# A change to a kernel

A Trainium2 kernel in raw Bass. Each change is traced through the code before it is run; then its result is given, and at the end why.

## The inputs

From the reference program:

~~~python
kernel_name = 'mk_prb_d2_jaxref_r8_26be14'
~~~

The reference program's inputs, by name, type and shape:

~~~text
L0_attn_x: float32 [32, 256, 128]
L0_attn_Wq: float32 [128, 128]
L0_attn_bq: float32 [128]
L0_attn_Wk: float32 [128, 128]
L0_attn_bk: float32 [128]
L0_attn_Wv: float32 [128, 128]
L0_attn_bv: float32 [128]
L0_attn_Wo: float32 [128, 128]
L0_attn_bo: float32 [128]
L0_ffn_gate_w: float32 [8, 128]
L0_ffn_wg: float32 [8, 128, 176]
L0_ffn_wu: float32 [8, 128, 176]
L0_ffn_wd: float32 [8, 176, 128]
L0_ffn_swg: float32 [128, 352]
L0_ffn_swu: float32 [128, 352]
L0_ffn_swd: float32 [352, 128]
L1_attn_Wq: float32 [128, 128]
L1_attn_bq: float32 [128]
L1_attn_Wk: float32 [128, 128]
L1_attn_bk: float32 [128]
L1_attn_Wv: float32 [128, 128]
L1_attn_bv: float32 [128]
L1_attn_Wu: float32 [128, 128]
L1_attn_bu: float32 [128]
L1_attn_Wo: float32 [128, 128]
L1_attn_bo: float32 [128]
L1_attn_scale: float32 [128]
L1_ffn_w_router: float32 [8, 128]
L1_ffn_w1: float32 [8, 128, 512]
L1_ffn_b1: float32 [8, 512]
L1_ffn_w2: float32 [8, 512, 128]
L1_ffn_b2: float32 [8, 128]
~~~

## The kernel

This version passes the check below. Parts that the changes do not touch are left out, as marked.

~~~python
import itertools
from contextlib import ExitStack
import concourse.bass as bass
import numpy as np
from concourse import mybir
from concourse.alu_op_type import AluOpType as ALU
F32 = mybir.dt.float32
I32 = mybir.dt.int32
BF16 = mybir.dt.bfloat16
F32R = mybir.dt.float32r
ACT = mybir.ActivationFunctionType
AX = mybir.AxisListType.X
P = 128
B, S, C = 32, 256, 128
TOK = B * S
NT = TOK // P
GT = 4
NG = NT // GT
ST = 16
NS = NT // ST
# ... lines 21 to 32 stand in the diff
NPAD = E + NDUMMY
H0, D0 = 16, 8
H1, D1 = 8, 16
# ... lines 36 to 38 left out
F0P = 192
F0T = F0 - P
FS = 352
FSC = [(0, 128), (128, 128), (256, 96)]
F1 = 512
NC1 = F1 // P
W0COLS = 2 * F0P + 2 * C
W1COLS = F1 + NC1 * C + NC1 + C
# ... lines 47 to 69 left out
         {2: (0, 0, 6), 3: (0, 6, 12), 4: (0, 12, 17), 5: (0, 17, 22), 6: (0, 22, 27), 7: (0, 27, 32), **LATER_SENDS})
LEAD = 2
STEPS0 = NG + LEAD + 2
# ... lines 73 to 91 stand in the diff
    return sum(len(g) for s, g in LOGITS.items() if s < step)
def ranks_before(layer, step):
    return sum(s < step for s in RANKS[layer])
# ... lines 95 to 115 left out
def constants():
    p = np.arange(P)
    blocks = {
# ... lines 119 to 123 left out
        "head_of_32": (p[:, None] // D1) % HEADS32 == np.arange(HEADS32)[None, :],
        "row": p[:, None] == np.arange(2)[None, :],
        "first": np.broadcast_to(E - np.arange(E), (P, E)),
        "regions": np.broadcast_to(np.arange(E) * REGION, (P, E)),
        "number": p[:, None],
        "twice": 2 * (np.arange(NT)[None, :] * P + p[:, None]),
    }
    at, cols = {}, 0
    for name, block in blocks.items():
        at[name] = (cols, block.shape[1])
# ... lines 134 to 140 stand in the diff
        self.e, self.sem, self.n = engine, sem, 0
    def __call__(self, ins):
# ... lines 143 to 145 left out
def build(nc, t, out):
    const_np, at = constants()
    with ExitStack() as ctx:
        pe, dve, act, pool, sp = nc.tensor, nc.vector, nc.scalar, nc.gpsimd, nc.sync
        def sb(name, shape, dt=F32):
            return ctx.enter_context(nc.sbuf_tensor(name, shape, dt))
        def sem(name):
            return ctx.enter_context(nc.semaphore(name))
        sent = nc.dram_tensor("sent", (DUMMY + NDUMMY * SLOTS, ROW), F32, kind="Internal").ap()
# ... lines 155 to 161 stand in the diff
        w_shared = sb("w_shared", [P, 2 * FS + 3 * C])
        gates = sb("gates", [P, 2, C])
        cols = sb("cols", [P, 2])
        bo1 = sb("bo1", [P, C])
        ones_bf = sb("ones_bf", [P, P], BF16)
        ones = sb("ones", [P, P])
# ... lines 168 to 170 left out
        bias = sb("bias", [P, 7 * C], F32R)
# ... lines 172 to 179 left out
        score, m1, m2, less, tmp, place, tmp2 = (sb(f"route{i}", [P, ST, E]) for i in range(7))
        logit = [sb(f"logit{i}", [P, ST, E]) for i in range(2)]
        choice_bf = sb("choice_bf", [P, ST, E], BF16)
        best, second, z, p1, p2, den, e2, sl, sl2 = (sb(f"gatev{i}", [P, ST]) for i in range(9))
        slot_i = [sb(f"slot{k}", [P, NS, ST], I32) for k in range(K)]
        scan = [sb(f"scan{i}", [P, 8 + ST, E]) for i in range(2)]
        ends = sb("ends", [P, NG + 1, E])
        tiles_i = sb("tiles_i", [P, NG + 1, E], I32)
        tiles_f = sb("tiles_f", [P, NG + 1, E])
        before = [sb(f"before{i}", [P, NG, 8 + E]) for i in range(2)]
# ... lines 190 to 202 stand in the diff
            return consts[:, a:a + n]
        ident = const("ident")
        wo1s = w_attn1[:, 4 * C:5 * C]
        ARENA = 98 * 1024
        arena = nc.sbuf_base
        arena += -arena % 64
        fence = sb("arena", [P, (ARENA + 64) // 4])
        def plan_of(prefix):
            at_byte = [arena]
# ... lines 212 to 218 left out
        a0 = plan_of("a0")
        rows = [[a0(f"rows{i}", [P, ST, ROW]) for i in range(NS)]]
        q0 = [a0(f"q{i}", [P, 512]) for i in range(2)]
        q0e = a0("qe", [P, 512])
        k0 = [a0(f"k{i}", [P, 512]) for i in range(2)]
        k0e = a0("ke", [P, 512])
        v0 = [a0(f"v{i}", [P, 512]) for i in range(2)]
        kvT0 = [a0(f"kvT{i}", [P, 2 * P]) for i in range(2)]
# ... lines 227 to 244 stand in the diff
        ktok1 = a1("ktok", [P, 2 * P])
# ... lines 246 to 266 stand in the diff
        const_dma, weight_dma, out_dma = sem("const_dma"), sem("weight_dma"), sem("out_dma")
        dummy_dma, padding_dma, tails_dma = sem("dummy_dma"), sem("padding_dma"), sem("tails_dma")
# ... lines 269 to 275 left out
        table_made, table_done = sem("table_made"), sem("table_done")
        send_dma = [sem(f"send_dma{i}") for i in range(NS)]
# ... lines 278 to 282 left out
        in_dma = [sem(f"in_dma{i}") for i in range(NIN)]
        stage_dma = [sem(f"stage_dma{i}") for i in range(NSTAGE)]
        ret_dma = [sem(f"ret_dma{i}") for i in range(NOUT)]
        w_hi_here, w_lo_here, x_hi_here, x_lo_here = sem("w_hi_here"), sem("w_lo_here"), sem("x_hi_here"), sem("x_lo_here")
        xt_done, up_done, act_done, hid_ready = sem("xt_done"), sem("up_done"), sem("act_done"), sem("hid_ready")
        down_done, side_ready, out_ready = sem("down_done"), sem("side_ready"), sem("out_ready")
# ... lines 289 to 297 left out
        SEND16 = 16 * ST * K
# ... lines 299 to 301 left out
        by_token = back[0:TRASH, :].rearrange("(s p k) c -> p s (k c)", p=P, k=K)
        def Xg(g):
            return X[:, GT * g:GT * g + GT, :]
        def xTg(g):
            return xT[:, GT * g:GT * g + GT, :]
        def flat(ap):
# ... lines 308 to 316 stand in the diff
                engine.wait_ge(x_joined, n - NJOIN + 1)
            engine.dma_start(joined[n % NJOIN][:].rearrange("p s k c -> p s (k c)"), by_token[:, GT * g:GT * (g + 1), :]).then_inc(joined_dma[n % NJOIN], 16)
        def sync_program():
            def load_x(g):
                sp.dma_start(Xg(g), x_in[:, GT * g:GT * (g + 1), :]).then_inc(x_dma[g], 16)
            for g in range(GPS):
                load_x(g)
            sp.wait_ge(const_dma, NCONST * 16)
            for g in range(GPS, 6):
                load_x(g)
            sp.wait_ge(weight_dma, NWEIGHT * 16)
            for g in range(6, NG):
                load_x(g)
            sp.wait_ge(pads_made, 1)
            sp.dma_start(sent[DUMMY:DUMMY + NDUMMY * SLOTS, :].rearrange("(n p) c -> p n c", p=P),
                         pads[:, 0:NDUMMY, :, :].rearrange("p n s c -> p (n s) c")).then_inc(dummy_dma, 16)
            sp.wait_ge(pads_made, 2)
            sp.dma_start(padding.rearrange("(n p) c -> p n c", p=P),
                         pads[:].rearrange("p n s c -> p (n s) c")).then_inc(padding_dma, 16)
            for layer in range(2):
                sp.wait_ge(planned, layer + 1)
# ... lines 338 to 345 stand in the diff
                sp.wait_ge(dummy_dma, 16)
# ... lines 347 to 362 stand in the diff
                        load_results(sp, g)
        def tensor_program():
            def transposes(layer, g, b):
                i = layer * NG + g
                pe.wait_ge(rows_ready, i + 1)
                for j in range(GT):
                    m = pe.transpose(bank[b][:, j * P:(j + 1) * P], rows[layer][g // GPS][:, (g % GPS) * GT + j, 0:C], ident)
                m.then_inc(tr_done, 1)
            def logits(layer, groups, b):
                pe.wait_ge(xT_ready, layer * NG + groups[-1] + 1)
                for i, (g, j) in enumerate(itertools.product(groups, range(GT))):
                    m = pe.matmul(bank[b][:, E * i:E * i + C], xTg(g)[:, j, :], gates[:, layer, :], start=True, stop=True)
                m.then_inc(logits_done, len(groups))
            def ranks(layer, s, b):
                pe.wait_ge(chosen, layer * NS + s + 1)
                pe.matmul(bank[b][:, 0:ST * E], before_bf[:], flat(choice_bf[:]), start=True, stop=True)
# ... lines 379 to 385 stand in the diff
            def bias_by_feature(b, a):
                pe.matmul(bank[b], bias[:, a:a + C], ones_r[:], start=True, stop=False)
            def queries0(g):
# ... lines 389 to 397 left out
                pe.matmul(bank[0], w_attn0[:, 0:C], flat(xTg(g)), start=True, stop=True).then_inc(q0_done, 1)
# ... lines 399 to 422 left out
            def shared_gate(g, c, b=3):
                c0, n = FSC[c]
# ... lines 425 to 436 left out
                pe.matmul(bank[b + 2 * c % 3][0:n, :], w_shared[:, c0:c0 + n], flat(xTg(g)), start=True, stop=True).then_inc(sg_done, 1)
            def shared_up(g, c, b=3):
                c0, n = FSC[c]
# ... lines 440 to 442 left out
                pe.matmul(bank[b + (2 * c + 1) % 3][0:n, :], w_shared[:, FS + c0:FS + c0 + n], flat(xTg(g)), start=True, stop=True).then_inc(su_done, 1)
# ... lines 444 to 518 left out
                    mixing0(e)
                    output0(e)
            def rows_to_columns(layer, n, b):
# ... lines 522 to 536 stand in the diff
            def up0(n):
                b = 3 * (n % 2)
                pe.wait_ge(w_lo_here, n + 1)
# ... lines 540 to 544 left out
                product(bank[b + 1], n, F0P + 64).then_inc(up_done, 1)
                product(bank[b + 2], n, P).then_inc(up_done, 1)
            def down0(n):
                if n >= 1:
                    pe.wait_ge(out_ready, n)
                if n in LATE:
                    pe.wait_ge(x_late, shared_order(LATE[n]) - NG + len(LATE) + 1)
                pe.wait_ge(hid_ready, 2 * n + 2)
# ... lines 553 to 559 stand in the diff
                if c == 0:
                    pe.wait_ge(w_lo_here, i + 1)
                    pe.wait_ge(x_lo_here, i + 1)
                if n >= 1:
                    pe.wait_ge(act_done, 2 * NTILES + NC1 * (n - 1) + c + 1)
                product(bank[c], i, c * P).then_inc(up_done, 1)
            def down1(n):
                i = NTILES + n
                b = 5 + n % 2
                if n >= 2:
                    pe.wait_ge(out_ready, i - 1)
                pe.wait_ge(act_done, 2 * NTILES + NC1 * n + NC1)
# ... lines 572 to 578 stand in the diff
                pe.wait_ge(sh_ready, 3 * shared_order(LATE[n]) + 3)
                for i in range(GT):
                    for c in range(3):
# ... lines 582 to 585 left out
            def next_layer(n):
                if n in EX_COLUMNS or n in (EX_LOGITS, EX_RANKS):
# ... lines 588 to 594 left out
            def next_layer_read(n):
                if n in EX_COLUMNS:
                    pe.wait_ge(xT_ready, NG + EX_COLUMNS[n] + 1)
# ... lines 598 to 623 left out
            def q_of(g):
# ... lines 625 to 629 left out
                pe.matmul(bank[0], w_attn1[:, 0:C], flat(xTg(g)), start=False, stop=True).then_inc(q1_done, 1)
            def k_of(g):
# ... lines 632 to 635 left out
                pe.matmul(bank[1], w_attn1[:, C:2 * C], flat(xTg(g)), start=False, stop=True).then_inc(k1_done, 1)
# ... lines 637 to 642 left out
            def u_of(g):
                pe.wait_ge(k1_ready, g + 1)
                bias_by_feature(1, 6 * C)
                pe.matmul(bank[1], w_attn1[:, 3 * C:4 * C], flat(xTg(g)), start=False, stop=True).then_inc(u1_done, 1)
# ... lines 647 to 661 left out
            def energies(e, s):
                i = 2 * e + s
                if i == 0:
                    pe.wait_ge(ranks_read, NS + 1)
# ... lines 666 to 676 left out
            def from_state(e):
                if e >= 1:
                    pe.wait_ge(sq_ready, e)
                pe.wait_ge(ranks_read, NS + ranks_before(1, e + LEAD + 2))
# ... lines 681 to 708 left out
            pe.wait_ge(out_ready, NTILES)
# ... lines 710 to 771 left out
        def vector_program():
# ... lines 773 to 794 left out
            def first_choice(layer, s):
                L, first = logit[s % 2][:], rows[layer][s][:, :, FIRST]
# ... lines 797 to 799 left out
                own(dve.tensor_tensor(tmp[:], tmp[:], over_j(const("first")), ALU.mult))
                own(dve.tensor_reduce(first, tmp[:], AX, ALU.max))
            def without_first(layer, s):
                L, first = logit[s % 2][:], rows[layer][s][:, :, FIRST]
                own(dve.tensor_tensor(m1[:], tmp[:], over_e(first), ALU.is_equal))
                dve.tensor_tensor(score[:], L, over_e(best[:]), ALU.subtract).then_inc(shifted, 1)
# ... lines 806 to 809 left out
                own(dve.tensor_tensor(tmp[:], tmp[:], over_j(const("first")), ALU.mult))
# ... lines 811 to 813 left out
            def read_ranks(layer, s):
                old = ends[:, GPS * s, :]
                b = ranks_bank(layer, [n for n, other in RANKS[layer].items() if other == s][0])
                dve.wait_ge(ranks_done, layer * NS + s + 1)
                own(dve.tensor_copy(scan[0][:, 8:, :], blocks(bank[b][:, ST * E:2 * ST * E], E)))
                dve.tensor_tensor(place[:], blocks(bank[b][:, 0:ST * E], E), over_j(old), ALU.add).then_inc(ranks_read, 1)
                own(dve.tensor_tensor(scan[1][:, 8:, :], scan[0][:, 8:, :], scan[0][:, 7:7 + ST, :], ALU.add))
                own(dve.tensor_tensor(scan[0][:, 8:, :], scan[1][:, 8:, :], scan[1][:, 6:6 + ST, :], ALU.add))
            def scan_ranks(layer, s):
# ... lines 823 to 825 left out
                dve.wait_ge(ranks_read, layer * NS + s + 1)
# ... lines 827 to 836 left out
            def probabilities(layer, s):
                dve.wait_ge(exps_here, layer * NS + s + 1)
# ... lines 839 to 843 left out
            def row_gates(layer, s):
# ... lines 845 to 848 left out
                dve.tensor_tensor(rows[layer][s][:, :, GATE + 1], p2[:], sl2[:], ALU.mult).then_inc(placed, 1)
            def order_of_tiles(layer, s):
                regions = const("regions").unsqueeze(1)
                number = const("number")
                end, begin, mine, part = place[:], less[:], tmp[:], tmp2[:]
# ... lines 854 to 865 left out
                dve.scalar_tensor_tensor(begin, begin, float(SLOTS), regions.to_broadcast([P, NG, E]), ALU.mult, ALU.add)
                own(dve.tensor_scalar(past[:, 1:], flat(end), number, None, ALU.is_le))
                own(dve.tensor_tensor(flat(mine), past[:, 0:NG * E], past[:, 1:], ALU.subtract))
                own(dve.tensor_tensor(part, mine, begin, ALU.mult))
                own(dve.tensor_reduce(tile_of[:, 0:1], flat(part), AX, ALU.add))
                own(dve.tensor_tensor(part, mine, const("first").unsqueeze(1).to_broadcast([P, NG, E]), ALU.mult))
                own(dve.tensor_reduce(tile_of[:, 1:2], flat(part), AX, ALU.add))
                own(dve.tensor_scalar(tile_of[:, 2:3], end[:, NG - 1, E - 1:E], -float(SLOTS), float(DUMMY), ALU.mult, ALU.add))
                own(dve.scalar_tensor_tensor(tile_of[:, 0:1], past[:, NG * E:], tile_of[:, 2:3], tile_of[:, 0:1], ALU.mult, ALU.add))
                own(dve.scalar_tensor_tensor(tile_of[:, 0:1], number, float(SLOTS), tile_of[:, 0:1], ALU.mult, ALU.add))
# ... lines 876 to 888 stand in the diff
            def route(layer, step, slot):
                s, names = ROUTE[layer].get(step, NO_ROUTE)
# ... lines 891 to 893 left out
            dve.memset(ones[:], 1.0)
# ... lines 895 to 900 left out
            def constants_once():
                dve.wait_ge(const_dma, NCONST * 16)
                dve.tensor_copy(before_bf[:], const("before"))
# ... lines 904 to 910 left out
                dve.scalar_tensor_tensor(bias[:], bias[:].bitcast(F32), const("row")[:, 0:1], bias_raw[:], ALU.mult, ALU.add).then_inc(consts_made, 1)
# ... lines 912 to 920 left out
            def keys0(g, h):
                src = blocks(bank[1 + h], 2 * C)
# ... lines 923 to 927 left out
                dve.scalar_tensor_tensor(kk, src[:, :, 0:C], 1.0, ke, ALU.add, ALU.max).then_inc(k0_ready, 1)
            def state0(e):
# ... lines 930 to 932 left out
                dve.tensor_tensor(blocks(kvT0[e % 2][:]), blocks(bank[6][:, 0:2 * P]),
                                  const("heads0").unsqueeze(1).to_broadcast([P, 2, P]), ALU.mult).then_inc(kvT0_ready, 1)
# ... lines 935 to 948 left out
            def add_output0(e):
                dve.wait_ge(y0_done, e + 1)
                dve.tensor_tensor(flat(Xg(e)), flat(Xg(e)), bank[7], ALU.add).then_inc(x_att, 1)
# ... lines 952 to 981 left out
                route(0, step, 3)
            def split_weights(layer, n):
# ... lines 984 to 1006 stand in the diff
                up = bank[b + 1][0:P, :] if c == 0 else bank[b + 2][64:64 + F0T, :]
                dve.wait_ge(act_done, 2 * n + c + 1)
# ... lines 1009 to 1011 left out
                dve.tensor_tensor(hid[n % 2][c][0:k, :], gate_s[c][0:k, :], up, ALU.mult).then_inc(hid_ready, 1)
            def weigh(layer, n, b):
                i = layer * NTILES + n
# ... lines 1015 to 1028 stand in the diff
                dve.wait_ge(joined_dma[n % NJOIN], 16 * (n // NJOIN + 1))
                own(dve.tensor_tensor(Xg(g), Xg(g), j[:, :, 0, :], ALU.add))
                dve.tensor_tensor(Xg(g), Xg(g), j[:, :, 1, :], ALU.add).then_inc(x_joined, 1)
            for i in range(2):
                m = dve.memset(hid[i][1][:], 0.0)
            own(m)
            def late_hidden(g, c, b):
                n = FSC[c][1]
                shared_gated(g, c, late_s, b)
                if g > min(LATE.values()):
                    dve.wait_ge(late_done, g - min(LATE.values()))
                dve.tensor_tensor(late_h[c][0:n, :], late_s[c][0:n, :], bank[b + (2 * c + 1) % 3][0:n, :], ALU.mult).then_inc(sh_ready, 1)
# ... lines 1041 to 1091 left out
            def state1(g):
                dve.wait_ge(state1_done, g + 1)
                dve.tensor_tensor(blocks(kv1[g % 2][:]), blocks(bank[2][:, 0:2 * P]),
                                  const("heads1").unsqueeze(1).to_broadcast([P, 2, P]), ALU.mult).then_inc(kv1_ready, 1)
            def mask_energies(e, s):
# ... lines 1097 to 1100 left out
                dve.tensor_tensor(blocks(en1[0][i % 2][:]), blocks(pair[2][:]),
                                  const("causal").unsqueeze(1).to_broadcast([P, 8, P]), ALU.mult).then_inc(en_dve, 1)
# ... lines 1103 to 1172 left out
        def scalar_program():
            own = Chain(act, act_own)
            for dst, src in ((consts[:], t["consts"]), (pad_addresses[:], t["pad_addresses"]), (gates[:], t["gates"]),
                             (cols[:], t["cols"]), (bias_raw[:], t["bias"])):
                act.dma_start(dst, src).then_inc(const_dma, 16)
            for dst, src in ((w_attn0[:], t["w_attn0"]), (w_attn1[:], t["w_attn1"]), (w_shared[:], t["w_shared"]), (bo1[:], t["bo1"])):
                act.dma_start(dst, src).then_inc(weight_dma, 16)
# ... lines 1180 to 1186 left out
            def columns(layer, g, b):
                act.wait_ge(tr_done, layer * NG + g + 1)
                act.activation(flat(xTg(g)), bank[b], ACT.Copy).then_inc(xT_ready, 1)
            def keep_logits(layer, step):
# ... lines 1191 to 1193 left out
                if layer * NS + s >= 2:
                    act.wait_ge(chosen, layer * NS + s - 1)
                act.activation(logit[s % 2][:, a:a + n, :], blocks(bank[b][:, 0:E * n], E), ACT.Copy).then_inc(logits_here, len(groups))
# ... lines 1197 to 1202 left out
            def exponentials(layer, s):
                act.wait_ge(shifted, layer * NS + s + 1)
# ... lines 1205 to 1211 left out
            def keys0(g, h):
                src = blocks(bank[1 + h], 2 * C)
# ... lines 1214 to 1221 left out
                act.activation(vv, src[:, :, C:2 * C], ACT.Copy).then_inc(v0_ready, 1)
            def mixing0(e):
# ... lines 1224 to 1226 left out
                act.activation(mix0[e % 2][:], bank[6][:, 2 * P:4 * P], ACT.Copy).then_inc(mix0_ready, 1)
# ... lines 1228 to 1235 left out
            for step in range(STEPS0):
# ... lines 1237 to 1260 left out
                if new:
                    for k, n in enumerate(COLUMNS.get(step, ())):
# ... lines 1263 to 1266 left out
                if any("b" in n for n in names):
                    exponentials(0, s)
# ... lines 1269 to 1278 stand in the diff
                act.activation(x_hi[i % 2][:], bank[b], ACT.Copy).then_inc(x_hi_here, 1)
            def silu(n, c):
# ... lines 1281 to 1285 left out
                act.activation(gate_s[c][0:k, :], bank[b + 2 * c][0:k, :], ACT.Silu).then_inc(act_done, 1)
            def gelu(n, c):
                i = NTILES + n
                b1 = F1 + NC1 * C + c
# ... lines 1290 to 1296 stand in the diff
                if n + 1 < NTILES:
                    split_weights(0, n + 1)
                    split_rows(0, n + 1, 6)
                if n in LATE:
                    for c in range(3):
                        shared_tanh(LATE[n], c, late_s, 3 * (n % 2))
                silu(n, 0)
                silu(n, 1)
                if n in EX_JOIN:
                    results_back(act, last_tile(EX_JOIN[n]))
# ... lines 1307 to 1333 left out
            def keys_by_token(g):
# ... lines 1335 to 1337 left out
                act.activation(ktok1[:], bank[2][:, 0:2 * P], ACT.Copy).then_inc(ktok_ready, 1)
            def copy_energies(e, s):
# ... lines 1340 to 1343 left out
                act.activation(en1[1][i % 2][:], pair[3][:], ACT.Copy, scale=0.5).then_inc(en_copied, 1)
# ... lines 1345 to 1399 left out
        def pool_program():
# ... lines 1401 to 1411 left out
            def send(layer, s, a, b):
                if a == 0:
                    pool.wait_ge(placed, layer * NS + s + 1)
                for jk in range(a, b):
                    j, k = jk // K, jk % K
                    pool.indirect_dma_start(out=sent, out_offset=bass.IndirectOffsetOnAxis(ap=slot_i[k][:, s, j:j + 1], axis=0),
                                            in_=rows[layer][s][:, j, :], in_offset=None).then_inc(send_dma[s], 16)
            for step in range(STEPS0):
# ... lines 1420 to 1424 left out
                if step == 0:
                    pool.wait_ge(const_dma, NCONST * 16)
                    pool.tensor_copy(pads[:, 0:NDUMMY, :, TOK2], pad_addresses[:, E:NPAD, :]).then_inc(pads_made, 1)
                if step == 2:
                    pool.wait_ge(dummy_dma, 16)
                    pool.tensor_copy(pads[:, :, :, TOK2], pad_addresses[:, 0:E, :]).then_inc(pads_made, 1)
                if sends:
                    send(0, sends[0], (sends[1] + sends[2]) // 2, sends[2])
            def give_back(layer, n):
# ... lines 1434 to 1441 stand in the diff
                if n in EX_RSTD:
                    inverse_deviation(1, EX_RSTD[n], GPS)
# ... lines 1444 to 1477 left out
def kernel(**inputs):
# ... lines 1479 to 1483 left out
    def padded_rows(a, n):
        return np.concatenate([a, np.zeros((*a.shape[:-2], n - a.shape[-2], a.shape[-1]), a.dtype)], axis=-2)
    wd = padded_rows(i["L0_ffn_wd"], 2 * P)
    wu = i["L0_ffn_wu"]
    experts0 = np.concatenate([padded(i["L0_ffn_wg"], F0P), padded(wu[:, :, P:], 64), wu[:, :, 0:P], wd[:, 0:P], wd[:, P:2 * P]], axis=2)
    w2 = i["L1_ffn_w2"].reshape(E, NC1, P, C).transpose(0, 2, 1, 3).reshape(E, P, NC1 * C)
    b1 = i["L1_ffn_b1"].reshape(E, NC1, P).transpose(0, 2, 1)
    b2 = np.broadcast_to(i["L1_ffn_b2"][:, None, :], (E, P, C))
    experts1 = np.concatenate([i["L1_ffn_w1"], w2, b1, b2], axis=2)
    swd = padded_rows(i["L0_ffn_swd"], 3 * P)
    bias = np.concatenate([i[f"L0_attn_b{n}"] for n in "kvo"] + [i[f"L1_attn_b{n}"] for n in "qkvu"])[None, :]
# ... lines 1495 to 1501 stand in the diff
        "w_attn0": np.concatenate([i[f"L0_attn_W{n}"].T for n in "qkvo"], axis=1),
        "w_attn1": np.concatenate([i[f"L1_attn_W{n}"].T for n in "qkvuo"], axis=1),
        "w_shared": np.concatenate([i["L0_ffn_swg"], i["L0_ffn_swu"], swd[0:P], swd[P:2 * P], swd[2 * P:3 * P]], axis=1),
        "bo1": np.broadcast_to(i["L1_attn_bo"][None, :], (P, C)),
# ... lines 1506 to 1518 left out
~~~

## The check

Each version is built for the chip and then run in the instruction-level simulator with its race detector on. The run must end, and the outputs must be finite and agree with the reference within bounds. A version can fail by a data race, a semaphore race, a deadlock, NaN or inf, wrong values, a read of memory that it has not written, or a refusal by the build. The simulator fills memory that was never written with NaN and refuses most reads of bytes that still belong to an earlier tile.

## Change 1, to the kernel above

~~~diff
--- before.py
+++ after.py
@@ -21,12 +21,14 @@
 GPS = ST // GT
 E = 8
 K = 2
-SLOTS = 512
-SUB = SLOTS // P
-NTILES = (K * TOK - E) // SLOTS + E
+SLOTS = 256
+HALF = SLOTS // P
+SUB = 2 * HALF
+NHALVES = (K * TOK - E) // SLOTS + E
+NTILES = (NHALVES + 1) // 2
 REGION = TOK + SLOTS
 DUMMY = E * REGION
-NDUMMY = NTILES - K * TOK // SLOTS
+NDUMMY = 2 * NTILES - K * TOK // SLOTS
 ROW = C + 4
 TOK2, FIRST, GATE = C, C + 1, C + 2
 TRASH = K * TOK
@@ -73,19 +75,19 @@
 STEPS1 = NG + LEAD + 3
 NSTAGE, NIN, NOUT, NJOIN, NSIDE = 4, 4, 4, 3, 6
 LATE = {6: 8, 13: 9, 20: 10, 27: 11}
-EX_JOIN = {2 * g + 15: g for g in range(11)}
-EX_STATS = {2 * g + 17: g for g in range(8)}
-EX_RSTD = {22: 0, 30: 4}
-EX_SHIFT = {29: (0, 1, 2, 3), 37: (4, 5, 6, 7)}
-EX_ROWS = {30 + g: g for g in range(4)}
-EX_COLUMNS = {31 + g: g for g in range(4)}
-EX_LOGITS, EX_EXPS, EX_RANKS = 35, 37, 38
-EX_ROUTE = {36: "ab", 37: "c", 38: "de", 39: "fgh"}
-LAST_JOIN = {2 * g + 12: g for g in range(14)}
-LAST_ADD = {2 * g + 14: g for g in range(13)}
-LAST_STORE = {2 * g + 16: g for g in range(12)}
+EX_JOIN = {2 * g + 12: g for g in range(11)}
+EX_STATS = {2 * g + 14: g for g in range(8)}
+EX_RSTD = {19: 0, 27: 4}
+EX_SHIFT = {26: (0, 1, 2, 3), 34: (4, 5, 6, 7)}
+EX_ROWS = {27 + g: g for g in range(4)}
+EX_COLUMNS = {28 + g: g for g in range(4)}
+EX_LOGITS, EX_EXPS, EX_RANKS = 32, 34, 35
+EX_ROUTE = {33: "ab", 34: "c", 35: "de", 36: "fgh"}
+LAST_JOIN = {2 * g + 9: g for g in range(14)}
+LAST_ADD = {2 * g + 11: g for g in range(13)}
+LAST_STORE = {2 * g + 13: g for g in range(12)}
 def last_tile(g):
-    return min(2 * g + 8, NTILES - 1)
+    return min(2 * g + 5, NTILES - 1)
 def columns_before(step):
     return sum(len(g) for s, g in COLUMNS.items() if s < step)
 def logits_before(step):
@@ -134,7 +136,7 @@
         cols += block.shape[1]
     return np.concatenate([b.astype(np.float32) for b in blocks.values()], axis=1), at
 def padding_addresses():
-    n = np.arange(NPAD * SUB).reshape(1, NPAD, SUB)
+    n = np.arange(NPAD * HALF).reshape(1, NPAD, HALF)
     return (TRASH + 2 * (n * P + np.arange(P).reshape(P, 1, 1))).astype(np.float32)
 class Chain:
     def __init__(self, engine, sem):
@@ -155,7 +157,9 @@
         padding = nc.dram_tensor("padding", (E * SLOTS, ROW), F32, kind="Internal").ap()
         back = nc.dram_tensor("back", (TRASH + 2 * NPAD * SLOTS, C), F32, kind="Internal").ap()
         X = sb("X", [P, NT, C])
-        xT = sb("xT", [P, NT, P])
+        xT_at = nc.sbuf_base + -nc.sbuf_base % 64
+        xT = nc.alloc_sbuf_tensor_at("xT", [P, NT, P], F32, offset=xT_at)
+        place_of_xT = sb("place_of_xT", [P, NT * P + 16])
         consts = sb("consts", [P, const_np.shape[1]])
         w_attn0 = sb("w_attn0", [P, 4 * C])
         w_attn1 = sb("w_attn1", [P, 5 * C])
@@ -190,13 +194,13 @@
         tiles_sum = sb("tiles_sum", [P, NG])
         past = sb("past", [P, 1 + NG * E])
         tile_of = sb("tile_of", [P, 3])
-        spread = sb("spread", [P, 2, 64])
-        tile_first = [sb(f"tile_first{n}", [P, NTILES]) for n in range(2)]
-        table_i = [sb(f"table_i{n}", [P, 2, NTILES], I32) for n in range(2)]
+        spread = sb("spread", [P, 2, 80])
+        tile_first = [sb(f"tile_first{n}", [P, 2 * NTILES]) for n in range(2)]
+        table_i = [sb(f"table_i{n}", [P, 2, 2 * NTILES], I32) for n in range(2)]
         starts_i = [sb(f"starts_i{n}", [P, E], I32) for n in range(2)]
         rms = sb("rms", [P, 2, 4, GT])
-        gate_t = [sb(f"gate_t{i}", [P, 3, SUB]) for i in range(NSIDE)]
-        address = [sb(f"address{i}", [P, SUB], I32) for i in range(NSIDE)]
+        gate_t = [sb(f"gate_t{i}", [P, 6, 2, HALF]) for i in range(NSIDE)]
+        address = [sb(f"address{i}", [P, 2, HALF], I32) for i in range(NSIDE)]
         v_heads = [sb(f"v_heads{i}", [P, HEADS32, GT, C]) for i in range(2)]
         def const(name):
             a, n = at[name]
@@ -227,18 +231,17 @@
         mix0 = [a0(f"mix{i}", [P, 2 * C]) for i in range(2)]
         sh_s = [a0(f"sh_s{i}", [P, 512]) for i in range(3)]
         sh_h = [[a0(f"sh_h{i}{c}", [P, 512]) for c in range(3)] for i in range(2)]
-        pads = a0("pads", [P, E, SUB, ROW])
+        pads = a0("pads", [P, E, HALF, ROW])
         bias_raw = a0("bias_raw", [P, 7 * C])
-        pad_addresses = a0("pad_addresses", [P, NPAD, SUB])
+        pad_addresses = a0("pad_addresses", [P, NPAD, HALF])
         a1 = plan_of("a1")
         rows1 = [a1(f"rows{i}", [P, ST, ROW]) for i in range(1, NS)]
-        a1("gap", [P, NSTAGE * 1160 + NIN * SUB * ROW - (NS - 1) * ST * ROW])
-        rows.append([a1("rows0", [P, ST, ROW])] + rows1)
+        k1 = a1("k", [P, 512])
+        a1("gap", [P, NSTAGE * 2 * W0COLS + NIN * SUB * ROW - (NS - 1) * ST * ROW - 512])
         sq1 = a1("sq", [P, 512])
         uo1 = [a1(f"uo{i}", [P, 512]) for i in range(2)]
         u1 = [a1(f"u{1 - i}", [P, 512]) for i in range(2)][::-1]
         q1 = [a1(f"q{i}", [P, 512]) for i in range(2)]
-        k1 = a1("k", [P, 512])
         e1 = [a1(f"e{i}", [P, 512]) for i in range(2)]
         kh1 = [[a1(f"kh{i}{s}", [P, 512]) for s in range(HEADS32)] for i in range(2)]
         th1 = [a1(f"th{i}", [P, 512]) for i in range(2)]
@@ -246,21 +249,24 @@
         kv1 = [a1(f"kv{i}", [P, 2 * P]) for i in range(2)]
         en1 = [[a1(f"en{half}{i}", [P, 1024]) for i in range(2)] for half in range(2)]
         ex = plan_of("ex")
-        stage = [ex(f"stage{i}", [P, max(W0COLS, W1COLS)]) for i in range(NSTAGE)]
+        stage0 = [ex(f"stage{i}", [P, 2, W0COLS]) for i in range(NSTAGE)]
         tile_in = [ex(f"tile_in{i}", [P, SUB, ROW]) for i in range(NIN)]
-        ex("rows0", [P, ST, ROW])
         tile_out = [ex(f"tile_out{i}", [P, SUB, C]) for i in range(NOUT)]
-        w_hi = [ex(f"w_hi{i}", [P, 512], F32R) for i in range(2)]
-        w_lo = [ex(f"w_lo{i}", [P, 512], F32R) for i in range(2)]
+        w_hi = [ex(f"w_hi{i}", [P, 2, 512], F32R) for i in range(2)]
         x_hi = [ex(f"x_hi{i}", [P, 512], F32R) for i in range(2)]
         x_lo = [ex(f"x_lo{i}", [P, 512], F32R) for i in range(2)]
         hid = [[ex(f"hid{i}{c}", [P, 512]) for c in range(NC1)] for i in range(2)]
         gate_s = [ex(f"gate_s{i}", [P, 512]) for i in range(2)]
         late_h = [hid[0][2], hid[0][3], hid[1][2]]
-        late_s = [ex(f"late_s{i}", [P, 512]) for i in range(3)]
-        b2o = ex("b2o", [P, C])
-        ex("gap", [P, C])
+        late_s = [hid[1][3]] + [ex(f"late_s{i}", [P, 512]) for i in range(2)]
+        b2o = ex("b2o", [P, 2, C])
         joined = [ex(f"joined{i}", [P, GT, K, C]) for i in range(NJOIN)]
+        rows.append([ex("rows0", [P, ST, ROW])] + rows1)
+        stage_at = ([arena + i * 8 * W0COLS for i in range(NSTAGE)], [xT_at + i * 20 * P * 4 for i in range(3)] + [arena])
+        stage1 = [nc.alloc_sbuf_tensor_at(f"ex_stage1{i}", [P, 2, W1COLS], F32, offset=a) for i, a in enumerate(stage_at[1])]
+        stage = (stage0, stage1)
+        w_lo = [[nc.alloc_sbuf_tensor_at(f"ex_w_lo{layer}{i}", [P, 2, (W0COLS, W1COLS)[layer]], F32R, offset=a)
+                 for i, a in enumerate(places)] for layer, places in enumerate(stage_at)]
         pair = [ctx.enter_context(nc.psum_tensor(f"pair{i}", [P, 1024], F32)) for i in range(4)]
         bank = [pair[i // 2][:, 512 * (i % 2):512 * (i % 2 + 1)] for i in range(8)]
         x_dma = [sem(f"x_dma{g}") for g in range(NG)]
@@ -308,9 +314,13 @@
             return ap.rearrange("p a b -> p (a b)")
         def blocks(ap, b=P):
             return ap.rearrange("p (a b) -> p a b", b=b)
+        def returns(i):
+            return HALF if i % NTILES == NTILES - 1 and NHALVES % 2 else SUB
+        def returned(i):
+            return 16 * sum(returns(j) for j in range(i % NOUT, i + 1, NOUT))
         def results_back(engine, i):
             for j in range(i - NOUT + 1, i + 1):
-                engine.wait_ge(ret_dma[j % NOUT], 16 * SUB * (j // NOUT + 1))
+                engine.wait_ge(ret_dma[j % NOUT], returned(j))
         def load_results(engine, n):
             layer, g = n // NG, n % NG
             if n >= NJOIN:
@@ -338,8 +348,8 @@
                 sp.wait_ge(padding_dma, 16)
                 for e in range(E):
                     r = sp.value_load(starts_i[layer][0:1, e:e + 1], min_val=0, max_val=DUMMY - SLOTS)
-                    sp.dma_start(sent[bass.ds(r, SLOTS), :].rearrange("(s p) c -> p s c", p=P),
-                                 padding[e * SLOTS:(e + 1) * SLOTS, :].rearrange("(s p) c -> p s c", p=P)).then_inc(tails_dma, 16)
+                    sp.dma_start(sent[bass.ds(r, SLOTS), :].rearrange("(p s) c -> p s c", p=P),
+                                 padding[e * SLOTS:(e + 1) * SLOTS, :].rearrange("(p s) c -> p s c", p=P)).then_inc(tails_dma, 16)
                 for s in range(NS):
                     sp.wait_ge(send_dma[s], SEND16 * (layer + 1))
                 sp.wait_ge(tails_dma, 16 * E * (layer + 1))
@@ -347,16 +357,19 @@
                 ncols = (W0COLS, W1COLS)[layer]
                 for n in range(NTILES):
                     i = layer * NTILES + n
-                    e = sp.value_load(table_i[layer][0:1, 0, n:n + 1], min_val=0, max_val=E - 1)
-                    first = sp.value_load(table_i[layer][0:1, 1, n:n + 1], min_val=0, max_val=DUMMY + (NDUMMY - 1) * SLOTS)
                     if i - NIN >= 0:
                         sp.wait_ge(xt_done, i - NIN + 1)
                         sp.wait_ge(side_ready, i - NIN + 1)
-                    sp.dma_start(tile_in[i % NIN][:], sent[bass.ds(first, SLOTS), :].rearrange("(s p) c -> p s c", p=P)).then_inc(in_dma[i % NIN], 16)
+                    for h in range(2):
+                        first = sp.value_load(table_i[layer][0:1, 1, 2 * n + h:2 * n + h + 1], min_val=0, max_val=DUMMY + (NDUMMY - 1) * SLOTS)
+                        sp.dma_start(tile_in[i % NIN][:, HALF * h:HALF * (h + 1), :],
+                                     sent[bass.ds(first, SLOTS), :].rearrange("(p s) c -> p s c", p=P)).then_inc(in_dma[i % NIN], 16)
                     if i - NSTAGE >= 0:
                         sp.wait_ge(out_ready, i - NSTAGE + 1)
-                    sp.dma_start(stage[i % NSTAGE][:, 0:ncols],
-                                 t[f"experts{layer}"][bass.ds(e, 1), :, :].rearrange("a p n -> p (a n)")).then_inc(stage_dma[i % NSTAGE], 16)
+                    for h in range(2):
+                        e = sp.value_load(table_i[layer][0:1, 0, 2 * n + h:2 * n + h + 1], min_val=0, max_val=E - 1)
+                        sp.dma_start(stage[layer][i % NSTAGE][:, h, 0:ncols],
+                                     t[f"experts{layer}"][bass.ds(e, 1), :, :].rearrange("a p n -> p (a n)")).then_inc(stage_dma[i % NSTAGE], 16)
                 if layer == 0:
                     for g in range(len(EX_JOIN), NG):
                         results_back(sp, last_tile(g))
@@ -379,7 +392,7 @@
                 pe.matmul(bank[b][:, ST * E:2 * ST * E], ones_bf[:], flat(choice_bf[:]), start=True, stop=True).then_inc(ranks_done, 1)
             def tile_table(layer, b):
                 pe.wait_ge(table_made, layer + 1)
-                pe.matmul(bank[b][:, 0:P], ones[:], flat(spread[:]), start=True, stop=True).then_inc(table_done, 1)
+                pe.matmul(bank[b][:, 0:160], ones[:], flat(spread[:]), start=True, stop=True).then_inc(table_done, 1)
             def bias_by_token(b, a, n):
                 pe.matmul(blocks(bank[b], n), ones_r[:, 0:P], bias[:, a:a + n].unsqueeze(1).to_broadcast([P, 512 // n, n]),
                           start=True, stop=False, skip_group_check=True)
@@ -522,15 +535,18 @@
                 i = layer * NTILES + n
                 if n >= 1:
                     pe.wait_ge(x_lo_here, i)
-                pe.wait_ge(in_dma[i % NIN], 16 * (i // NIN + 1))
+                pe.wait_ge(in_dma[i % NIN], 32 * (i // NIN + 1))
                 for s in range(SUB):
                     m = pe.transpose(bank[b][:, s * P:(s + 1) * P], tile_in[i % NIN][:, s, 0:C], ident)
                 m.then_inc(xt_done, 1)
             def product(o, i, c0):
-                wh, wl = w_hi[i % 2][:, c0:c0 + P], w_lo[i % 2][:, c0:c0 + P]
-                pe.matmul(o, wh, x_hi[i % 2][:], start=True, stop=False)
-                pe.matmul(o, wh, x_lo[i % 2][:], start=False, stop=False)
-                return pe.matmul(o, wl, x_hi[i % 2][:], start=False, stop=True)
+                for h in range(2):
+                    wh, wl = w_hi[i % 2][:, h, c0:c0 + P], w_lo[i // NTILES][i % NSTAGE][:, h, c0:c0 + P]
+                    of_half = slice(SLOTS * h, SLOTS * (h + 1))
+                    pe.matmul(o[:, of_half], wh, x_hi[i % 2][:, of_half], start=True, stop=False)
+                    pe.matmul(o[:, of_half], wh, x_lo[i % 2][:, of_half], start=False, stop=False)
+                    m = pe.matmul(o[:, of_half], wl, x_hi[i % 2][:, of_half], start=False, stop=True)
+                return m
             def banks_of_up0(n):
                 if n >= 2:
                     pe.wait_ge(hid_ready, 2 * (n - 2) + 2)
@@ -553,7 +569,7 @@
                 for i in range(SUB):
                     for c in range(2):
                         m = pe.matmul(bank[7][:, i * C:(i + 1) * C], hid[n % 2][c][:, i * P:(i + 1) * P],
-                                      stage[n % NSTAGE][:, 2 * F0P + c * C:2 * F0P + (c + 1) * C], start=(c == 0), stop=(c == 1))
+                                      stage[0][n % NSTAGE][:, i // HALF, 2 * F0P + c * C:2 * F0P + (c + 1) * C], start=(c == 0), stop=(c == 1))
                 m.then_inc(down_done, 1)
             def up1(n, c):
                 i = NTILES + n
@@ -572,7 +588,7 @@
                 for s in range(SUB):
                     for c in range(NC1):
                         m = pe.matmul(bank[b][:, s * C:(s + 1) * C], hid[n % 2][c][:, s * P:(s + 1) * P],
-                                      stage[i % NSTAGE][:, F1 + c * C:F1 + (c + 1) * C], start=(c == 0), stop=(c == NC1 - 1))
+                                      stage[1][i % NSTAGE][:, s // HALF, F1 + c * C:F1 + (c + 1) * C], start=(c == 0), stop=(c == NC1 - 1))
                 m.then_inc(down_done, 1)
             def late_down(n):
                 pe.wait_ge(out_ready, n)
@@ -876,13 +892,13 @@
                 own(dve.tensor_scalar(tile_of[:, 1:2], tile_of[:, 1:2], 1.0, None, ALU.max))
                 if layer == 1:
                     dve.wait_ge(table_done, 1)
-                dve.tensor_scalar(spread[:, 0, :], ident[:, 0:64], tile_of[:, 0:1], 1.0 / SLOTS, ALU.mult, ALU.mult)
-                dve.tensor_scalar(spread[:, 1, :], ident[:, 0:64], tile_of[:, 1:2], None, ALU.mult).then_inc(table_made, 1)
+                dve.tensor_scalar(spread[:, 0, :], ident[:, 0:80], tile_of[:, 0:1], 1.0 / SLOTS, ALU.mult, ALU.mult)
+                dve.tensor_scalar(spread[:, 1, :], ident[:, 0:80], tile_of[:, 1:2], None, ALU.mult).then_inc(table_made, 1)
             def tile_table(layer, s):
                 b = (0, 3)[layer]
                 dve.wait_ge(table_done, layer + 1)
-                dve.tensor_scalar(table_i[layer][:, 1, :], bank[b][:, 0:NTILES], float(SLOTS), None, ALU.mult)
-                own(dve.tensor_copy(tile_first[layer][:], bank[b][:, 64:64 + NTILES]))
+                dve.tensor_scalar(table_i[layer][:, 1, :], bank[b][:, 0:2 * NTILES], float(SLOTS), None, ALU.mult)
+                own(dve.tensor_copy(tile_first[layer][:], bank[b][:, 80:80 + 2 * NTILES]))
                 dve.tensor_scalar(table_i[layer][:, 0, :], tile_first[layer][:], -1.0, float(E), ALU.mult, ALU.add).then_inc(planned, 1)
             routing = {"a": first_choice, "b": without_first, "c": second_choice, "d": read_ranks, "e": scan_ranks,
                        "f": slots, "g": probabilities, "h": row_gates, "i": order_of_tiles, "j": tile_table}
@@ -984,23 +1000,26 @@
                 i = layer * NTILES + n
                 u = (2 * F0P, F1)[layer]
                 dve.wait_ge(w_hi_here, i + 1)
-                dve.tensor_tensor(w_lo[i % 2][:, 0:u], stage[i % NSTAGE][:, 0:u], w_hi[i % 2][:, 0:u].bitcast(F32), ALU.subtract).then_inc(w_lo_here, 1)
+                dve.tensor_tensor(w_lo[layer][i % NSTAGE][:, :, 0:u], stage[layer][i % NSTAGE][:, :, 0:u], w_hi[i % 2][:, :, 0:u].bitcast(F32), ALU.subtract).then_inc(w_lo_here, 1)
             def split_rows(layer, n, b):
                 i = layer * NTILES + n
                 dve.wait_ge(x_hi_here, i + 1)
                 dve.tensor_tensor(x_lo[i % 2][:], bank[b], x_hi[i % 2][:].bitcast(F32), ALU.subtract).then_inc(x_lo_here, 1)
             def side(layer, n):
                 i = layer * NTILES + n
-                r, gt = tile_in[i % NIN], gate_t[i % NSIDE]
-                mine = tile_first[layer][:, n:n + 1]
-                dve.wait_ge(in_dma[i % NIN], 16 * (i // NIN + 1))
+                r = tile_in[i % NIN][:].rearrange("p (h s) c -> p h s c", h=2)
+                first, second, gate1, gate2, gate = (gate_t[i % NSIDE][:, k, :, :] for k in range(5))
+                mine = tile_first[layer][:, 2 * n:2 * n + 2].unsqueeze(2).to_broadcast([P, 2, HALF])
+                dve.wait_ge(in_dma[i % NIN], 32 * (i // NIN + 1))
                 if i >= NSIDE:
                     j = i - NSIDE
-                    dve.wait_ge(ret_dma[j % NOUT], 16 * SUB * (j // NOUT + 1))
-                dve.scalar_tensor_tensor(gt[:, 0, :], r[:, :, FIRST], mine, r[:, :, GATE], ALU.is_equal, ALU.mult)
-                own(dve.scalar_tensor_tensor(gt[:, 1, :], r[:, :, FIRST], mine, r[:, :, GATE + 1], ALU.not_equal, ALU.mult))
-                own(dve.tensor_tensor(gt[:, 2, :], gt[:, 0, :], gt[:, 1, :], ALU.add))
-                dve.scalar_tensor_tensor(address[i % NSIDE][:], r[:, :, FIRST], mine, r[:, :, TOK2], ALU.not_equal, ALU.add).then_inc(side_ready, 1)
+                    dve.wait_ge(ret_dma[j % NOUT], returned(j))
+                dve.tensor_tensor(first, r[:, :, :, FIRST], mine, ALU.is_equal)
+                own(dve.tensor_tensor(second, r[:, :, :, FIRST], mine, ALU.not_equal))
+                dve.tensor_tensor(gate1, first, r[:, :, :, GATE], ALU.mult)
+                own(dve.tensor_tensor(gate2, second, r[:, :, :, GATE + 1], ALU.mult))
+                dve.tensor_tensor(gate, gate1, gate2, ALU.add)
+                dve.tensor_tensor(address[i % NSIDE][:], second, r[:, :, :, TOK2], ALU.add).then_inc(side_ready, 1)
             def hidden0(n, c):
                 b = 3 * (n % 2)
                 k = (P, F0T)[c]
@@ -1015,14 +1034,17 @@
                 o = tile_out[i % NOUT]
                 src = blocks(bank[b], C)
                 if i >= NOUT:
-                    dve.wait_ge(ret_dma[i % NOUT], 16 * SUB * (i // NOUT))
+                    dve.wait_ge(ret_dma[i % NOUT], returned(i - NOUT))
                 dve.wait_ge(down_done, i + 1)
                 if layer == 1:
-                    b2 = stage[i % NSTAGE][:, F1 + NC1 * C + NC1:F1 + NC1 * C + NC1 + C]
-                    own(dve.tensor_tensor(b2o[:], b2, bo1[:], ALU.add))
-                    own(dve.tensor_tensor(o[:], src, b2o[:].unsqueeze(1).to_broadcast([P, SUB, C]), ALU.add))
+                    b2 = stage[1][i % NSTAGE][:, :, F1 + NC1 * C + NC1:F1 + NC1 * C + NC1 + C]
+                    own(dve.tensor_tensor(b2o[:], b2, bo1[:].unsqueeze(1).to_broadcast([P, 2, C]), ALU.add))
+                    by_half = o[:].rearrange("p (h s) c -> p h s c", h=2)
+                    own(dve.tensor_tensor(by_half, src.rearrange("p (h s) c -> p h s c", h=2),
+                                          b2o[:].unsqueeze(2).to_broadcast([P, 2, HALF, C]), ALU.add))
                     src = o[:]
-                dve.tensor_tensor(o[:], src, gate_t[i % NSIDE][:, 2, :].unsqueeze(2).to_broadcast([P, SUB, C]), ALU.mult).then_inc(out_ready, 1)
+                gate = gate_t[i % NSIDE][:, 4, :, :].rearrange("p h s -> p (h s)")
+                dve.tensor_tensor(o[:], src, gate.unsqueeze(2).to_broadcast([P, SUB, C]), ALU.mult).then_inc(out_ready, 1)
             def collect(layer, g):
                 n = layer * NG + g
                 j = joined[n % NJOIN]
@@ -1269,10 +1291,10 @@
             def split_weights(layer, n):
                 i = layer * NTILES + n
                 u = (2 * F0P, F1)[layer]
-                act.wait_ge(stage_dma[i % NSTAGE], 16 * (i // NSTAGE + 1))
+                act.wait_ge(stage_dma[i % NSTAGE], 32 * (i // NSTAGE + 1))
                 if n >= 2:
                     act.wait_ge(up_done, 3 * (n - 1) if layer == 0 else 3 * NTILES + NC1 * (n - 1))
-                act.activation(w_hi[i % 2][:, 0:u], stage[i % NSTAGE][:, 0:u], ACT.Copy).then_inc(w_hi_here, 1)
+                act.activation(w_hi[i % 2][:, :, 0:u], stage[layer][i % NSTAGE][:, :, 0:u], ACT.Copy).then_inc(w_hi_here, 1)
             def split_rows(layer, n, b):
                 i = layer * NTILES + n
                 act.wait_ge(xt_done, i + 1)
@@ -1290,7 +1312,10 @@
                 act.wait_ge(up_done, 3 * NTILES + NC1 * n + c + 1)
                 if c == 0 and n >= 2:
                     act.wait_ge(down_done, i - 1)
-                act.activation(hid[n % 2][c][:], bank[c], ACT.Gelu, bias=stage[i % NSTAGE][:, b1:b1 + 1]).then_inc(act_done, 1)
+                for h in range(2):
+                    of_half = slice(SLOTS * h, SLOTS * (h + 1))
+                    m = act.activation(hid[n % 2][c][:, of_half], bank[c][:, of_half], ACT.Gelu, bias=stage[1][i % NSTAGE][:, h, b1:b1 + 1])
+                m.then_inc(act_done, 1)
             split_weights(0, 0)
             split_rows(0, 0, 6)
             for n in range(NTILES):
@@ -1434,8 +1459,8 @@
                 i = layer * NTILES + n
                 pool.wait_ge(out_ready, i + 1)
                 pool.wait_ge(side_ready, i + 1)
-                for s in range(SUB):
-                    pool.indirect_dma_start(out=back, out_offset=bass.IndirectOffsetOnAxis(ap=address[i % NSIDE][:, s:s + 1], axis=0),
+                for s in range(returns(i)):
+                    pool.indirect_dma_start(out=back, out_offset=bass.IndirectOffsetOnAxis(ap=address[i % NSIDE][:, s // HALF, s % HALF:s % HALF + 1], axis=0),
                                             in_=tile_out[i % NOUT][:, s, :], in_offset=None).then_inc(ret_dma[i % NOUT], 16)
             for n in range(NTILES):
                 give_back(0, n)
@@ -1495,7 +1520,7 @@
     arrays = {
         "x": i["L0_attn_x"].reshape(TOK, C),
         "consts": constants()[0],
-        "pad_addresses": np.broadcast_to(padding_addresses(), (P, NPAD, SUB)),
+        "pad_addresses": np.broadcast_to(padding_addresses(), (P, NPAD, HALF)),
         "gates": np.stack([padded(i["L0_ffn_gate_w"].T, C), padded(i["L1_ffn_w_router"].T, C)], axis=1),
         "cols": np.stack([i["L0_attn_bq"], i["L1_attn_scale"]], axis=1),
         "bias": padded_rows(np.concatenate([bias, bias], axis=0), P),
~~~

### Trace

1. Hunks in order.
- Constants: SLOTS 256, HALF 2, SUB 4, NHALVES, NTILES and NDUMMY.
- Schedule: EX_* and LAST_* keys down by 3, `last_tile` 2g+5.
- Padding addresses by HALF. `xT` at a fixed offset with a placeholder.
- `spread`, `tile_first`, `table_i`, `gate_t`, `address` reshaped.
- Arena: `pads` smaller, `k1` moved, gap resized, `stage0`, `stage1` over `xT`, `w_lo` over `stage`, `late_s[0]` = `hid[1][3]`, `rows0` last.
- `returned(i)` replaces ret_dma formulas. SP: two tile loads and two weight loads per tile.
- PE: table 160 columns, in_dma 32 per tile, `product` and the down products by half.
- DVE: table, split, `side`, `weigh`. ACT: split, two Gelu calls. Pool: `returns(i)` scatters.

2. Counts. (16384-8)//256 = 63, so NHALVES = 71, NTILES = 36, NDUMMY = 72-64 = 8, NPAD = 16. `pads[:, 0:NDUMMY]` needs 8 of E = 8 and fits. The largest address is TRASH + 2·4095 + 1 = TRASH + 8191, and `back` has 2·16·256 = 8192 rows past TRASH. REGION = 8448 = 33·256, so dividing by SLOTS stays exact. Real halves number 64 to 71, so half 71 is always a dummy. The largest dummy start is DUMMY + 7·256, inside both max_val and the written dummy rows.

3. Is the layout change consistent? `padding` is stored "(n p)", while both sides of the tail copy use "(p s)", which is a plain row copy. `tile_in` takes row first+2p+s, and each row carries its own TOK2, FIRST and gates. The scatter uses column s of both address and tile_out. Rows stay paired.

4. Table. There are 72 halves against 80 columns of `ident`; the second block sits at 80:152 of a 160-column output, read as `bank[b][:, 80:80 + 2 * NTILES]`. This fits one bank. Whether columns 128:160 held something live in bank 0 or 3 is not printed; the ranks matmuls already write columns 0:256 of their bank. The tile-count rounding (854 to 865) is left out.

5. Does `last_tile` hold? After group g, 1024(g+1) rows need at most 4(g+1)-1+8 = 4g+11 halves, with last index 4g+10, which is tile 2g+5. At g = 15 that is half 70, tile 35. Joins run at 2g+12, the same distance of 7 as before, ending at 32. LAST_JOIN ends at 35, LAST_ADD at 35, LAST_STORE at 35, all inside 36 tiles. EX_RANKS = 35 and the "fgh" key 36 stand relative to NTILES as 38 and 39 did.

6. LATE is not shifted, so tile 27 now meets EX_RSTD and EX_ROWS. Late work at 27 concerns group 11, whose join comes at 34, and reads xT of group 11; EX_COLUMNS writes xT groups 0 to 3 from 28. The data are disjoint. The banks used by `next_layer` are left out, so their parity cannot be checked.

7. ret_dma. Tiles 35 and 71 scatter 2 columns, the others 4. `returned(35)` on semaphore 3 is 16·(8·4+2) = 544; tile 39 adds 64, giving `returned(39)` = 608. Tile 71 has residue 3: 16·(16·4+2+2) = 1088, matching Pool's issues. Can tile j+4 satisfy a wait for j? `weigh` waits `returned(i - NOUT)` before out_ready, and Pool issues after out_ready, so only tile j's increments are in flight.

8. in_dma and stage_dma. Two DMAs add 32; waits are `32 * (i // NIN + 1)` and `32 * (i // NSTAGE + 1)`. At i = 36 both give 320 after nine earlier uses of 32. The next issue waits for xt_done and side_ready, or out_ready, so both DMAs of one trip are always finished. The Trainium skill page on DMA asks for the full increment, and the full sum is what is waited for.

9. `w_lo` over `stage0`. One stage is 2·640·4 = 5120 bytes, and the places are arena + i·8·640 = 5120i, so they coincide. DVE writes the position it reads, columns 0:384, after w_hi_here, when ACT has read them. The down weights at 384:640 survive. The reload waits out_ready of the user, which follows its down product and so its up products. w_hi reuse at n waits up_done 3(n-1), covering tile n-2.

10. `stage1`. One is 2·1156·4 = 9248 bytes; the places are xT_at + 0, 10240 and 20480, ending at 29728 of 32768. The fourth, at arena, covers 0:9248 and meets `stage0[0]`, `stage0[1]` and two of `rows1`. i = 39 waits out_ready 36, all of layer 0, and SP has waited for every send_dma, so the rows have been read. Does layer 1 still read xT then? Readers printed are PE matmuls. planned = 2 needs table_done = 2 from PE, and the skill's TensorE page states that matmuls complete in program order. Whether the last projections precede that table matmul is in left-out lines; this is the riskiest alias.

11. Arena map, words. stage0 5120 plus tile_in 2112 = 7232. a1: rows1 6336, k1 512, gap 384 = 7232. k1 at 6336:6848 now meets tile_in[2] and [3], loaded at i = 38 and 39 after all layer-1 sends. The last routing needs logits of group 15, from the same xT columns as k of group 15; the final k1 reads are not printed. After 7232: tile_out 2048, w_hi 2048, x 2048, hid 4096, gate_s 1024, late_s 1024, b2o 256 gives 12544. a1: sq 512, uo 1024, u 1024, q 1024, e 1024, kh 2048, th 1024, ktok 256, kv 512, en 4096 also gives 12544. So `joined`, live into attention 1, stays clear. joined 3072 and rows0 2112 end at 24960 words = 99840 bytes, below 100352.

12. Parity. NTILES goes from odd to even. The first layer-1 tile now uses x_hi[0] at 4096 past the base, over e1[1]; earlier it used x_hi[1] over e1[1], so that pair is kept. w_hi[0] covers u1[0] and q1[0], buffers of even groups, the last being 14. The call site is left out.

13. `product` by half. Each half is start, add, add, then stop, before the next half starts in the same bank. The second start clears bits of the whole bank × quadrants, but the first half is already complete and only bits are cleared. No sum is lost.

14. `side`. `first` has no own chain but `second` behind it does, the pattern already used for `begin` and `past`. gate1 and gate2 follow it. `gate` is no longer chained; `weigh` reads it after down_done, which follows hid_ready from DVE in layer 0, and after chained instructions in layer 1. The place of the `side` calls is left out. Shapes are [P,2,2] throughout, with `mine` broadcast.

15. `weigh` has one PSUM input and at most three free dimensions. The b2 columns 1028:1156 end at W1COLS. Gelu counts once, after its second half. `late_s[0]` = hid[1][3] is unused by layer 0, whose chunks are 0 and 1. SBUF growth outside the arena is about 1.3 KB; the total cannot be formed.

16. Weighing: no printed line gives a fault. Counts, aliases and waits agree. The riskiest new access is the weight DMA into xT's bytes, held by SP's wait on `planned` and send_dma. The remaining risk is a race with late layer-1 readers of xT, k1 or u1. The forecast is a pass.

Verdict before the run: it passes the check (chance of passing: 77 in 100).

### Result

The version failed with a data race.

~~~text
RaceCondition: Single-core race (core 0)
WRITE(ex_w_hi0_117) without proper synchronization with prior op READ(a0_q1_55) which is PE instruction #628, but this WRITE is only synchronized with PE instructions through #624.
Prior Instruction I-5678 :  PE Matmult out=[dt.float32@pair3_set+768:[[1024, 128], [1, 128]]] in=[dt.float32@a0_mix1_65_set+128:[[256, 128], [1, 128]], dt.float32@a0_q1_55_set+256:[[512, 128], [1, 128]]] start_tensor_calc=False stop_tensor_calc=False tile_size=(128, 128) tile_position=(0, 0) 
Current Instruction I-15852 : ACT Activation wait:S[stage_dma0]>=32 out=[dt.float32r@ex_w_hi0_117_set:[[1024, 128], [512, 2], [1, 384]]] in=[dt.float32@ex_stage0_105_set:[[1280, 128], [640, 2], [1, 384]], 0, 1, 0] func=ActivationFunctionType.Copy  update:S[w_hi_here]++1
~~~

## Trying a fix

The current instruction is ACT's first `split_weights(0, 0)`, writing `w_hi[0]` after only `stage_dma0` >= 32. The prior one is PE #628, reading `q0[1]` from word 256 and `mix0[1]` into bank 7: likely the third product of `output0(15)`. ACT is ordered only behind PE #624. In arena words `q0[1]` is 8960:9472. The old order put `w_hi[0]` at 10912. The new one gives 5120 + 2112 + 2048 = 9280, so `w_hi[0]` is 9280:10304 and meets `q0[1]` from its word 320, inside the read. Moving `rows0` last and widening the stages set this off; trace step 11 compared only a1 here. A repair can order the first split after the last output product. `y0_done` at `NG` does that, and also covers `qe` and the keys beneath both `w_hi` buffers. Reversing the `q0` places would cure the named overlap. The other ex writes over a0 follow PE, DVE or SP waits already.

~~~diff
--- before.py
+++ after.py
@@ -1317,4 +1317,5 @@
                     m = act.activation(hid[n % 2][c][:, of_half], bank[c][:, of_half], ACT.Gelu, bias=stage[1][i % NSTAGE][:, h, b1:b1 + 1])
                 m.then_inc(act_done, 1)
+            act.wait_ge(y0_done, NG)
             split_weights(0, 0)
             split_rows(0, 0, 6)
~~~

`add_output0` waits `y0_done` for e + 1, so `NG` is the count after group 15, and PE's in-order completion covers every earlier PE reader. ACT's step loop lies before the new wait, so output 15 should need nothing behind it, and a deadlock is unlikely. No space or count changes. The remaining risk is a second alias that this one hid, chiefly in layer 1 at `w_hi`, `k1` or `stage1`, where the last attention readers stand in left-out lines. Chance of passing: 77 in 100.

The patched version passed the check.

The run confirms that waiting for `y0_done` at `NG` closes the reported race and that the build and simulated run end correctly; the patched version was not run on a chip. It does not test `qe`, the keys or the other aliases one by one. The patch cures the fault, keeps the new layout, and gives up the overlap of the first weight split with the last output products. "The other ex writes over a0 follow PE, DVE or SP waits already" and the `q0` reversal remark rest partly on left-out lines. The try was wrong to name the widened stages as a cause. They grew from 4640 to 5120 words in all and so moved `w_hi[0]` up by 480 words; taking the 2112 words of `rows0` from in front of it is what brought it down onto `q0[1]`. Placing `w_hi` elsewhere in `ex` is another place to mend.

## Why change 1 failed

A buffer that takes over arena bytes needs its first write ordered behind the last accesses of those bytes under the earlier plan. ACT's first call, `split_weights(0, 0)`, lacks such an order, because `if n >= 2` skips the `up_done` wait. The call for tile 1 skips it too, but it comes after `split_rows(0, 0, 6)`, whose wait for `xt_done` orders it behind a transpose that PE issues after its attention steps. Before the change `w_hi[0]` lay over `k0[1]` and `k0e`; `tile_out`, written after `down_done`, lay over `q0[1]`.

A chip could be harmed too: the Trainium skill's overview calls unsynchronised access by independent engines a real hazard, and overwritten queries would corrupt the attention output (not run).

The trace in hindsight. Step 11 went wrong. It laid `ex` against `a1` only, and step 16 then said falsely that the aliases agree, that no printed line gives a fault and that only late layer-1 readers remained a risk; step 12 again looked only at the layer-1 occupants of `w_hi[0]`. No step placed `q0 = [a0(f"q{i}", [P, 512]) for i in range(2)]`, although step 11 had the `ex` sizes needed to place `w_hi[0]`. Step 9 quoted the reuse wait for tile n-2 correctly, but did not ask what holds the write of tile 0, which has no such wait and no other wait on the last output products before it. The printed `split_weights` holds its first write by the weight DMA alone, which makes any buffer of the last attention steps beneath it suspect.

Step 6 also contains a false number: `EX_JOIN` has `range(11)`, so it ends with group 10 at tile 32. Group 11 has no join at 34; its results are loaded in the SP loop that starts at `len(EX_JOIN)`. This slip does not bear on the failure.

To carry over. When a hand-placed arena is resized, recompute each buffer's range against every plan that shares the bytes, the preceding phase included, and check the waits of the first write, where reuse waits are skipped.
